# A change to a kernel

A Trainium2 kernel in raw Bass. Each change is traced through the code before it is run; then its result is given, and at the end why.

## The inputs

From the reference program:

~~~python
kernel_name = 'mk_cond_seq_d4_seqx_r2_e0ac37'
~~~

The reference program's inputs, by name, type and shape:

~~~text
x: float32 [32, 128, 512]
cond_256: float32 [32, 128]
L0_cond_weight: float32 [512]
L0_cond_bias: float32 [512]
L0_cond_lin_w: float32 [512, 128]
L0_cond_lin_b: float32 [512]
L1_cond_norm_w: float32 [512, 128]
L1_cond_up_w: float32 [4096, 512]
L1_cond_down_w: float32 [512, 2048]
L2_cond_Wd: float32 [128, 512]
L2_cond_bd: float32 [128]
L2_cond_Wu: float32 [512, 128]
L2_cond_bu: float32 [512]
L2_cond_Wdd: float32 [65536, 128]
L2_cond_bdd: float32 [65536]
L2_cond_Wdu: float32 [65536, 128]
L2_cond_bdu: float32 [65536]
L3_cond_attn_gamma_w: float32 [512, 128]
L3_cond_attn_beta_w: float32 [512, 128]
L3_cond_W_q: float32 [512, 512]
L3_cond_W_k: float32 [512, 512]
L3_cond_W_v: float32 [512, 512]
L3_cond_W_o: float32 [512, 512]
L3_cond_attn_alpha_w: float32 [512, 128]
L3_cond_ffn_gamma_w: float32 [512, 128]
L3_cond_ffn_beta_w: float32 [512, 128]
L3_cond_gate_w: float32 [2048, 512]
L3_cond_hidden_w: float32 [2048, 512]
L3_cond_out_w: float32 [512, 2048]
L3_cond_out_b: float32 [512]
L3_cond_ffn_alpha_w: float32 [512, 128]
~~~

## The kernel

This version passes the check below. Parts that the changes do not touch are left out, as marked.

~~~python
import concourse.bass as bass
from concourse import mybir
F32 = mybir.dt.float32
F32R = mybir.dt.float32r
BF16 = mybir.dt.bfloat16
ACT = mybir.ActivationFunctionType
ALU = mybir.AluOpType
AX = mybir.AxisListType
P = 128
NT = 32
D = 512
C = D // P
H = 128
FF = 2048
NH = 16
DH = D // NH
HC = P // DH
BN = 128
J = FF // 512
Q = FF // P
MAGIC = 1.5 * 2.0 ** 23
DELTA = 0.1
GK = 8
GI = P // 4
FLUSH = 4
# ... lines 26 to 31 left out
LOOP = 4
LN_EPS, RMS_EPS = 1e-5, 1e-6
class Tile:
    def __init__(self, m, off, unroll=LOOP, count=NT):
        self.m, self.off, self.unroll, self.count = m, off, unroll, count
    def __add__(self, k):
        return Tile(self.m, self.off + k, self.unroll, self.count)
    def __sub__(self, k):
        return self + (-k)
    @property
    def static(self):
        return isinstance(self.m, int)
    @property
    def i(self):
        return self.m * self.unroll + self.off
    @property
    def exists(self):
        return not self.static or 0 <= self.i < self.count
    def slot(self, n):
        assert self.unroll % n == 0
        return self.off % n
# ... lines 53 to 71 left out
def pipeline(eng, body, start, loop_from, rounds, end, unroll=LOOP, count=NT):
    for t in range(start, loop_from):
        body(Tile(0, t, unroll, count))
    with eng.Fori(0, rounds) as m:
        for u in range(unroll):
            body(Tile(m, loop_from + u, unroll, count))
    for t in range(loop_from + unroll * rounds, end):
        body(Tile(0, t, unroll, count))
class Plan:
    def __init__(self, nc, base, prefix):
        self.nc, self.at, self.prefix = nc, base, prefix
    def __call__(self, name, shape, dtype=F32):
        size = 2 if dtype == BF16 else 4
        n = 1
        for s in shape[1:]:
            n *= s
        t = self.nc.alloc_sbuf_tensor_at(f"{self.prefix}_{name}", list(shape), dtype, offset=self.at)
        self.at += (n * size + 31) // 32 * 32
        assert self.at <= self.nc.sbuf_usable_end, (name, self.at)
        return t
def product3(nc, out, a, b, first, last):
    nc.tensor.matmul(out, a[0], b[0], start=first, stop=False)
    nc.tensor.matmul(out, a[0], b[1], start=False, stop=False)
    return nc.tensor.matmul(out, a[1], b[0], start=False, stop=last)
def flat(ap):
    return ap.rearrange("p a b -> p (a b)")
def build(nc, a, out):
    bank = [nc.alloc_psum_tensor(f"bank{i}", [P, 512], F32) for i in range(8)]
    g = Shared()
    g.bank = bank
    g.gen_dram = nc.dram_tensor("gen_dram", (NT, P, 2 * D), F32).ap()
    g.row_dram = nc.dram_tensor("row_dram", (3, NT, D), F32).ap()
    g.x1_dram = nc.dram_tensor("x1_dram", (NT, P, D), F32).ap()
    g.x3_dram = nc.dram_tensor("x3_dram", (NT, P, D), F32).ap()
    base = (nc.sbuf_base + 31) // 32 * 32
    keep = Plan(nc, base, "keep")
    g.ident = keep("ident", [P, P])
    g.ident_bf = keep("ident_bf", [P, P], BF16)
    g.cond_f = keep("cond_f", [P, 5 * C, NT])
    small = keep("small", [P, 8])
    g.mean_w, g.half_neg, g.eps = small[:, 0:4], small[:, 4:5], small[:, 5:7]
    after_keep = keep.at
    g.end_at = (nc.sbuf_usable_end - 3 * D * 4 - 32) // 32 * 32
    g.down_q = keep("down_q", [P, Q, D], BF16)
    held = []
    def sem(name):
        held.append(nc.alloc_semaphore(name))
        return held[-1]
    g.landed = [sem(f"landed{k}") for k in range(4)]
    g.split_hi, g.split_lo = sem("split_hi"), sem("split_lo")
    g.parts = [sem(f"parts{k}") for k in range(4)]
    with nc.Block() as block:
        last_of_a = phase_a(nc, sem, g, a, Plan(nc, keep.at, "a"), block)
        last_of_b = phase_b(nc, sem, g, a, Plan(nc, after_keep, "b"), block, last_of_a)
        phase_c(nc, sem, g, a, Plan(nc, after_keep, "c"), out, block, last_of_b)
    nc.clear_and_free_semaphores(held)
class Shared:
    pass
def gens_of(t):
    first = (t.i - FIRST_GEN_TILE) * GENS_PER_TILE
    return list(range(max(0, first), min(GENS, first + GENS_PER_TILE))) if t.i >= FIRST_GEN_TILE else []
def phase_a(nc, sem, g, a, sb, block):
    bank = g.bank
    up_hi = sb("up_hi", [P, J, C, 2, 512], F32R)
    lo_at = sb.at
    up_lo = sb("up_lo", [P, J, C, 2, 512], F32R)
    up_raw = Plan(nc, lo_at, "a_raw")("up_raw", [P, J, C, 2, 512])
    hidden = sb("hidden", [P, FF])
    h_q = sb("h_q", [P, FF], BF16)
    ones = Plan(nc, sb.at, "a_early")("ones", [P, P])
    hq_t = sb("hq_t", [P, Q, P], BF16)
    x0 = [sb(f"x0_{i}", [P, D]) for i in range(LOOP)]
    h_hi = [sb(f"h_hi{i}", [P, C, P], F32R) for i in range(2)]
    h_lo = [sb(f"h_lo{i}", [P, C, P], F32R) for i in range(2)]
    x_t = [sb(f"x{i}", [P, D]) for i in range(2)]
    shift = [sb(f"shift{i}", [P, D]) for i in range(2)]
    w2 = sb("w2", [P, D])
    x_n = sb("x_n", [P, D])
    stats = [sb(f"stats{i}", [P, 13]) for i in range(LOOP)]
    quant = [sb(f"quant{i}", [P, 5]) for i in range(LOOP)]
    w_sum = quant[LOOP - 1]
    part_max = sb("part_max", [P, J])
    cond = sb("cond", [P, NT])
    assert sb.at <= nc.sbuf_usable_end - 16384
    g.late_at = (nc.sbuf_usable_end - 16384) // 32 * 32
    sb.at = g.late_at
    down_raw = [Plan(nc, sb.at + k * 8192, "a_early")(f"down_raw{k}", [P, Q // C, D]) for k in range(2)]
    ring = [sb(f"ring{i}", [P, GK, P]) for i in range(2)]
    stage = [sb(f"stage{i}", [P, GI, FLUSH * GK]) for i in range(2)]
    early = Plan(nc, lo_at - 2 * C * 2 * 512 * 4, "a_early")
# ... lines 162 to 165 left out
    assert early.at <= lo_at
# ... lines 167 to 171 left out
    s_const, s_ident = sem("a_const"), sem("a_ident")
    s_feature, s_feature_ready = sem("a_feature"), sem("a_feature_ready")
    s_row, s_row_tanh = sem("a_row"), sem("a_row_tanh")
    s_rowc, s_rows_stored = sem("a_rowc"), sem("a_rows_stored")
    s_wsum, s_wtotal, s_wq, s_again = sem("a_wsum"), sem("a_wtotal"), sem("a_wq"), [sem("a_again0"), sem("a_again1")]
    s_ring, s_gen, s_gen_out = [sem("a_ring0"), sem("a_ring1")], sem("a_gen"), sem("a_gen_out")
    s_gen_stored = [sem("a_gen_stored0"), sem("a_gen_stored1")]
    names = """stats meanvar vareps rstd0 xhat xw x0 ss ms rstd1 xn xn_t h_hi h_lo gate val gelu hid
        pmax amax clip deq inv scale q1 q2 q3 hqt y x1""".split()
    s = {n: sem("a_s_" + n) for n in names}
    second = (2, 3, 0, 1)
    def run(body, start=0):
        for t in range(start, NT):
            body(Tile(0, t))
# ... lines 186 to 189 left out
    def _(sp):
        def load_x(t):
            sp.dma_start(x_t[t.slot(2)][:, :], a["x"][t.i, :, :]).then_inc(s_x[t.slot(2)], 16)
        def load_down(k, done):
            sp.dma_start(down_raw[k % 2][:, :, :], a["down_t"][:, k * Q // C:(k + 1) * Q // C, :]).then_inc(done, 16)
# ... lines 195 to 199 left out
        def flush(n):
            sp.wait_ge(s_gen_out, FLUSH * (n + 1))
            per = P // (FLUSH * GK)
            at = n // per * P + n % per * FLUSH * GK
            for j in range(4):
                sp.dma_start(g.gen_dram[:, j * GI:(j + 1) * GI, at:at + FLUSH * GK],
# ... lines 206 to 211 left out
        def store(t):
            if t.exists:
                wait(sp, s["x1"], t, 1, 1)
                sp.dma_start(g.x1_dram[t.i, :, :], x0[t.slot(LOOP)][:, :]).then_inc(s_stored[t.slot(2)], 16)
        def body(t):
            n = t + 2
            if n.exists:
                wait(sp, s["x0"], t, 1, 1)
                load_x(n)
# ... lines 221 to 224 left out
            if t.i == 0:
                for k in (2, 3):
                    sp.wait_ge(s_wsum, k - 1)
                    load_down(k, g.parts[k])
            if t.i == 1:
                for k in (0, 1):
                    sp.wait_ge(s_wq, 4 + 3 * (k + 1))
                    load_down(k, s_again[k])
                sp.wait_ge(s_wq, 4 + 3 * 3)
                load_gen(0)
                load_gen(1)
            for i in gens_of(t):
                if i + 2 < GENS:
                    load_gen(i + 2)
                if i % FLUSH == FLUSH - 1:
                    flush(i // FLUSH)
        sp.dma_start(cond[:, :], a["cond_t"]).then_inc(s_cond, 16)
        sp.dma_start(row_w[:, :, :], a["row_w"]).then_inc(s_row_w, 16)
        for k in range(3):
            sp.dma_start(row3[:, k, :], a["rows"][k:k + 1, :].to_broadcast([NT, D])).then_inc(s_rows, 16)
# ... lines 245 to 254 stand in the diff
        run(body)
        def final():
            body(Tile(0, NT))
            store(Tile(0, NT - 1))
        end.sync = final
    @block.gpsimd
    def _(pool):
        nc.gpsimd.memset(g.half_neg, -0.5).then_inc(s_const, 1)
        nc.gpsimd.memset(g.eps[:, 0:1], LN_EPS).then_inc(s_const, 1)
        nc.gpsimd.memset(g.eps[:, 1:2], RMS_EPS).then_inc(s_const, 1)
        nc.gpsimd.memset(ones[:, :], 1.0).then_inc(s_const, 1)
        nc.gpsimd.memset(g.ident[:, :], 0.0).then_inc(s_const, 1)
        pool.wait_ge(s_const, 5)
        nc.gpsimd.affine_select(out=g.ident[:, :], in_=g.ident[:, :], compare_op=ALU.not_equal, fill=1.0,
                                base=0, pattern=[[-1, P]], channel_multiplier=1).then_inc(s_ident, 1)
        pool.wait_ge(s_ident, 1)
        nc.gpsimd.tensor_copy(g.ident_bf[:, :], g.ident[:, :]).then_inc(s_ident, 1)
        pool.wait_ge(s_w2, 16)
        nc.gpsimd.tensor_tensor(w2[:, :], w2[:, :], w2[:, :], ALU.mult).then_inc(s_w2_ready, 1)
        pool.wait_ge(s_w2_ready, 1)
        def body(t):
            t = t + 1
            if not t.exists:
                return
            st = stats[t.slot(LOOP)]
            wait(pool, s["meanvar"], t, 1, 1)
            nc.gpsimd.tensor_tensor(st[:, 8:9], st[:, 7:8], g.eps[:, 0:1], ALU.add).then_inc(s["vareps"], 1)
            wait(pool, s["vareps"], t, 1, 1)
            nc.gpsimd.tensor_tensor(st[:, 9:10], st[:, 8:9], g.half_neg, ALU.pow).then_inc(s["rstd0"], 1)
            wait(pool, s["xhat"], t, 1, 1)
            wait_slot(pool, s_stored, t - LOOP, 1)
            nc.gpsimd.tensor_tensor(x0[t.slot(LOOP)][:, :], x_t[t.slot(2)][:, :], w2[:, :], ALU.mult)\
# ... lines 287 to 289 left out
            nc.gpsimd.tensor_tensor(x0[t.slot(LOOP)][:, :], x0[t.slot(LOOP)][:, :], shift[t.slot(2)][:, :],
                                    ALU.add).then_inc(s["x0"], 1)
            wait(pool, s["ss"], t, 1, 1)
            nc.gpsimd.tensor_tensor(st[:, 11:12], st[:, 10:11], g.eps[:, 1:2], ALU.add)\
                .then_inc(s["ms"], 1)
            wait(pool, s["ms"], t, 1, 1)
            nc.gpsimd.tensor_tensor(st[:, 12:13], st[:, 11:12], g.half_neg, ALU.pow).then_inc(s["rstd1"], 1)
        run(body, -1)
    @block.scalar
    def _(act):
        def weights_hi(j):
            act.wait_ge(g.landed[j], 16)
# ... lines 302 to 307 stand in the diff
                wait(act, s["q2"], t - 1, 1, 1)
                nc.scalar.activation(hidden[:, j * 512:(j + 1) * 512], gate_bank[j % 2][:, :], ACT.Gelu)\
                    .then_inc(s["gelu"], 1)
        def gen_out(t, k):
            for i in gens_of(t)[k:k + 1]:
                n, q = divmod(i, FLUSH)
                act.wait_ge(s_gen, i + 1)
                if i == 0:
                    act.wait_ge(s_wq, W_QUANTIZED)
                if n >= 2 and q == 0:
                    act.wait_ge(s_gen_stored[n % 2], 16 * 4 * (n // 2))
                nc.scalar.activation(stage[n % 2][:, :, q * GK:(q + 1) * GK].rearrange("q i k -> q k i"),
                                     gen_bank[:, 0:GK * GI].rearrange("q (k i) -> q k i", k=GK),
                                     ACT.Copy, scale=DELTA).then_inc(s_gen_out, 1)
# ... lines 322 to 329 stand in the diff
                wait(act, s["x0"], n, 1, 1)
                wait(act, s["xn_t"], n - 1, 1, 1)
# ... lines 332 to 339 stand in the diff
            if n.exists:
# ... lines 341 to 346 stand in the diff
                wait(act, s["xn_t"], n, 1, 1)
                wait(act, s["val"], n - 2, J, J)
                if n.i == 0:
                    act.wait_ge(s_feature_ready, 1)
                for c in range(C):
# ... lines 352 to 357 stand in the diff
            gen_out(t, 4)
        act.wait_ge(s_row_tanh, 1)
        nc.scalar.activation(row_out[:, 0, :], row_out[:, 0, :], ACT.Tanh).then_inc(s_row_tanh, 1)
        for v in (1, 2):
            act.wait_ge(s_row, v + 1)
            nc.scalar.activation(row_out[:, v, :], bank[2 + v][0:NT, :], ACT.Copy).then_inc(s_rowc, 1)
# ... lines 364 to 369 stand in the diff
                .then_inc(s_shift[t], 16)
        run(body, -1)
        end.scalar = body
    @block.vector
    def _(dve):
        def conditions():
            dve.wait_ge(s_feature, 1)
            flat_f = g.cond_f[:, :, :].rearrange("p v b -> p (v b)")
            nc.vector.tensor_scalar(flat_f[:, 0:C * NT], bank[0][:, 0:C * NT], 1.0, None, ALU.add)
            nc.vector.tensor_copy(flat_f[:, C * NT:512], bank[0][:, C * NT:512])
            nc.vector.tensor_copy(flat_f[:, 512:5 * C * NT], bank[1][:, 0:C * NT]).then_inc(s_feature_ready, 1)
        def rows_first():
            dve.wait_ge(s_rows, 48)
            dve.wait_ge(s_row, 1)
            nc.vector.tensor_tensor(row_out[:, 0, :], bank[2][0:NT, :], row3[:, 2, :], ALU.add).then_inc(s_row_tanh, 1)
        def rows_last():
            dve.wait_ge(s_row_tanh, 2)
            nc.vector.tensor_tensor(row_out[:, 0, :], row_out[:, 0, :], row3[:, 1, :], ALU.add).then_inc(s_row_tanh, 1)
            dve.wait_ge(s_row_tanh, 3)
            nc.vector.tensor_tensor(row_out[:, 0, :], row_out[:, 0, :], row3[:, 0, :], ALU.mult).then_inc(s_rowc, 1)
            dve.wait_ge(s_rowc, 3)
# ... lines 391 to 400 stand in the diff
            dve.wait_ge(s_wq, 1)
            nc.vector.tensor_scalar(g.mean_w[:, 0:1], w_sum[:, C:C + 1], 1.0 / (D * FF), 1e-5, ALU.mult, ALU.max)\
                .then_inc(s_wq, 1)
            dve.wait_ge(s_wq, 2)
            nc.vector.reciprocal(g.mean_w[:, 1:2], g.mean_w[:, 0:1]).then_inc(s_wq, 1)
            nc.vector.tensor_scalar(g.mean_w[:, 2:3], g.mean_w[:, 0:1], 1.0 / 127.0, None, ALU.mult).then_inc(s_wq, 1)
        def ternary(i):
            k = second[i]
            quantized = g.down_q[:, k * Q // C:(k + 1) * Q // C, :].rearrange("p q d -> p (q d)")
            if i >= 2:
                dve.wait_ge(s_again[k], 16)
            dve.wait_ge(s_wq, 4 + 3 * i)
            nc.vector.tensor_scalar(raw(k), raw(k), g.mean_w[:, 1:2], MAGIC, ALU.mult, ALU.add).then_inc(s_wq, 1)
            dve.wait_ge(s_wq, 5 + 3 * i)
            nc.vector.tensor_scalar(raw(k), raw(k), MAGIC, 1.0, ALU.subtract, ALU.min).then_inc(s_wq, 1)
            dve.wait_ge(s_wq, 6 + 3 * i)
            nc.vector.tensor_scalar(quantized, raw(k), -1.0, None, ALU.max).then_inc(s_wq, 1)
        def weights_lo(j):
            dve.wait_ge(g.split_hi, j + 1)
            lo, hi, of = (w[:, j, :, :, :].rearrange("p c v f -> p (c v f)") for w in (up_lo, up_hi, up_raw))
            nc.vector.tensor_tensor(lo, of, hi.bitcast(F32), ALU.subtract).then_inc(g.split_lo, 1)
        def multiply(t, j):
            if t.exists:
                wait(dve, s["val"], t, J, j + 1)
                wait(dve, s["gelu"], t, J, j + 1)
                part = hidden[:, j * 512:(j + 1) * 512]
                nc.vector.tensor_tensor(part, val_bank[j % 2][:, :], part, ALU.mult).then_inc(s["hid"], 1)
                wait(dve, s["hid"], t, J, j + 1)
                nc.vector.tensor_reduce(part_max[:, j:j + 1], part, AX.X, ALU.max, apply_absolute_value=True)\
                    .then_inc(s["pmax"], 1)
        def token_stats(t):
            wait_slot(dve, s_x, t, 1)
            nc.vector.bn_stats(stats[t.slot(LOOP)][:, 0:6], x_t[t.slot(2)][:, :]).then_inc(s["stats"], 1)
        def layer_norm(t):
            st = stats[t.slot(LOOP)]
            wait(dve, s["rstd0"], t, 1, 1)
            nc.vector.tensor_scalar(x_t[t.slot(2)][:, :], x_t[t.slot(2)][:, :], st[:, 6:7], st[:, 9:10],
                                    ALU.subtract, ALU.mult).then_inc(s["xhat"], 1)
        def h_lower(t):
            wait(dve, s["h_hi"], t, 1, 1)
            for c in range(C):
                done = nc.vector.scalar_tensor_tensor(
                    h_lo[t.slot(2)][:, c, :], tr_bank[:, c * P:(c + 1) * P], seq_col(g.cond_f, c, t),
                    h_hi[t.slot(2)][:, c, :].bitcast(F32), ALU.mult, ALU.subtract)
            done.then_inc(s["h_lo"], 1)
        def residual(p):
            if p.exists:
                wait(dve, s["y"], p, 1, 1)
# ... lines 449 to 454 stand in the diff
            if n.exists:
                token_stats(n)
            if p.exists:
                qt = quant[p.slot(LOOP)]
                wait(dve, s["pmax"], p, J, J)
            if n.exists:
                wait(dve, s["stats"], n, 1, 1)
            if p.exists:
                nc.vector.tensor_reduce(qt[:, 0:1], part_max[:, :], AX.X, ALU.max).then_inc(s["amax"], 1)
# ... lines 464 to 481 stand in the diff
                nc.vector.tensor_scalar(hidden[:, :], hidden[:, :], qt[:, 4:5], MAGIC, ALU.mult, ALU.add)\
                    .then_inc(s["q1"], 1)
                wait(dve, s["q1"], p, 1, 1)
                wait(dve, s["hqt"], p - 1, 16, 16)
                nc.vector.tensor_scalar(h_q[:, :], hidden[:, :], MAGIC, 127.0, ALU.subtract, ALU.min)\
                    .then_inc(s["q2"], 1)
                wait(dve, s["q2"], p, 1, 1)
                nc.vector.tensor_scalar(h_q[:, :], h_q[:, :], -128.0, None, ALU.max).then_inc(s["q3"], 1)
# ... lines 490 to 527 stand in the diff
            residual(Tile(0, NT - 1))
        end.vector = final
    @block.tensor
    def _(pe):
        def features():
            pe.wait_ge(s_cond, 16)
            pe.wait_ge(s_row_w, 16)
            for v in range(3):
                nc.tensor.matmul(bank[2 + v][0:NT, :], cond[:, :], row_w[:, v, :], start=True, stop=True)\
                    .then_inc(s_row, 1)
            pe.wait_ge(s_weights, 16)
            for v in range(5):
                for c in range(C):
# ... lines 541 to 544 left out
        def up(t, j):
            if not t.exists:
                return
            if j == 0:
                wait(pe, s["h_lo"], t, 1, 1)
            if t.i == 0:
                pe.wait_ge(g.split_lo, j + 1)
            for what, v, out, free in (("gate", 1, gate_bank, "gelu"), ("val", 0, val_bank, "hid")):
                wait(pe, s[free], t, J, j - 1)
                for c in range(C):
                    lhs = [h[t.slot(2)][:, c, :] for h in (h_hi, h_lo)]
                    rhs = [w[:, j, c, v, :] for w in (up_hi, up_lo)]
                    done = product3(nc, out[j % 2][:, :], lhs, rhs, c == 0, c == C - 1)
                done.then_inc(s[what], 1)
        def transpose_x(t):
            wait(pe, s["xn"], t, 1, 1)
            wait(pe, s["h_lo"], t - 1, 1, 1)
            for c in range(C):
                done = nc.tensor.transpose(tr_bank[:, c * P:(c + 1) * P], x_n[:, c * P:(c + 1) * P], g.ident[:, :])
            done.then_inc(s["xn_t"], 1)
        def generate(t, k):
            for i in gens_of(t)[k:k + 1]:
                pe.wait_ge(s_ring[i % 2], 16 * (i // 2 + 1))
                if i:
                    pe.wait_ge(s_gen_out, i)
                for j in range(4):
                    done = nc.tensor.matmul(
                        gen_bank[j * NT:(j + 1) * NT, 0:GK * GI].rearrange("b (k i) -> b k i", k=GK),
                        cond[:, :], ring[i % 2][:, :, j * GI:(j + 1) * GI], start=True, stop=True)
                done.then_inc(s_gen, 1)
        def down(p):
            if p.exists:
                wait(pe, s["hqt"], p, 16, 16)
                wait(pe, s["x1"], p - 1, 1, 1)
                if p.i == 0:
                    pe.wait_ge(s_wq, W_QUANTIZED)
                for f in range(Q):
                    done = nc.tensor.matmul(y_bank[:, :], hq_t[:, f, :], g.down_q[:, f, :],
                                            start=(f == 0), stop=(f == Q - 1))
                done.then_inc(s["y"], 1)
        def body(t):
# ... lines 586 to 598 stand in the diff
            generate(t, 2)
            up(t, 3)
            generate(t, 3)
            down(p)
# ... lines 603 to 608 stand in the diff
    return end
def seq_col(cond_f, row, t):
    if t.static:
        return cond_f[:, row, t.i:t.i + 1]
    return cond_f[:, row, bass.ds(t.i, 1)]
def phase_b(nc, sem, g, a, sb, block, of_a):
    bank = g.bank
    HV = DH + 1
    scale = float(NH / D) ** 0.5
    wt_hi = sb("wt_hi", [P, 4, C, D], F32R)
    lo_at = sb.at
    wt_lo = sb("wt_lo", [P, 4, C, D], F32R)
    slot = (2, 3, 0, 1)
    wt_raw = Plan(nc, lo_at, "b_raw")("wt_raw", [P, 4, C, D])
    first_sb = Plan(nc, g.end_at, "b_first")
    late = Plan(nc, g.late_at, "b_late")
    base, base_b = late("base", [P, 2 * D]), late("base_b", [P, 2 * D])
    adapter_at = sb.at
# ... lines 627 to 629 left out
    assert sb.at == adapter_at + 2 * 2 * C * P * 4
# ... lines 631 to 635 left out
    x2 = [sb(f"x2_{i}", [P, D]) for i in range(LOOP)]
    stats = [sb(f"stats{i}", [P, 8]) for i in range(LOOP)]
    q_s, k_s = sb("q_s", [P, D]), sb("k_s", [P, D])
    v_s = [sb(f"v_s{i}", [P, NH, HV]) for i in range(LOOP)]
# ... lines 640 to 654 left out
    assert sb.at <= last.x3_at
    sb.at = last.x3_at
# ... lines 657 to 673 left out
    before, end_of_a = Tile(0, -1), Tile(0, NT)
    @block.sync
    def _(sp):
# ... lines 677 to 690 left out
        load(Tile(0, 0))
        sp.wait_ge(of_a.s["hid"], J * NT)
        sp.wait_ge(s_const, 16)
        sp.dma_start(bu[:, :], a["rows"][3:4, :].to_broadcast([P, D])).then_inc(s_const, 16)
        def load_weights(k):
            sp.dma_start(wt_raw[:, slot[k], :, :], a["attn_w"][k, :, :, :]).then_inc(g.landed[k], 16)
# ... lines 697 to 717 left out
    def _(pool):
        pool.wait_ge(s_base, 32)
        nc.gpsimd.tensor_scalar(base_b[:, :], base_b[:, :], DELTA, None, ALU.mult).then_inc(s_base_ready, 1)
        pool.wait_ge(s_base_ready, 1)
        nc.gpsimd.tensor_tensor(base[:, :], base[:, :], base_b[:, :], ALU.add).then_inc(s_base_ready, 1)
        pool.wait_ge(s_base_ready, 2)
        def add_base(n):
            if n.exists:
                wait_slot(pool, s_x1, n, 2)
                nc.gpsimd.tensor_tensor(adapter[n.slot(2)][:, :], adapter[n.slot(2)][:, :], base[:, :], ALU.add)\
                    .then_inc(s["adp"], 1)
        add_base(Tile(0, 0))
        pool.wait_ge(s_const, 32)
        def body(t):
            n, w = t + 1, t - 2
            if n.exists:
                wait_slot(pool, s_x1, n, 2)
                wait(pool, s["x2"], n - 1, 1, 1)
                nc.gpsimd.tensor_tensor(x1_bu[:, :], x1[n.slot(2)][:, :], bu[:, :], ALU.add).then_inc(s["x1bu"], 1)
            if n.exists:
                st = stats[n.slot(LOOP)]
                wait(pool, s["ss"], n, 1, 1)
                nc.gpsimd.tensor_tensor(st[:, 1:2], st[:, 0:1], g.eps[:, 1:2], ALU.add).then_inc(s["eps"], 1)
# ... lines 741 to 743 left out
            if w.exists:
                wait(pool, s["ya"], w, 1, 1)
                wait_slot(pool, s_stored, w - 2, 1)
                nc.gpsimd.tensor_tensor(x3[w.slot(2)][:, :], x2[w.slot(LOOP)][:, :], y_alpha[:, :], ALU.add)\
# ... lines 748 to 757 left out
    def _(act):
        def weights_hi(k):
            act.wait_ge(g.landed[k], 16 + 16)
            nc.scalar.activation(flat(wt_hi[:, slot[k], :, :]), flat(wt_raw[:, slot[k], :, :]), ACT.Copy)\
                .then_inc(g.split_hi, 1)
# ... lines 763 to 772 left out
        def body(t, fill=lambda i: None):
            n, v, w = t + 1, t - 1, t - 2
            st = stats[n.slot(LOOP)]
# ... lines 776 to 803 left out
            if n.exists:
                wait(act, s["x2"], n, 1, 1)
                wait(act, s["xnt_ps"], n - 1, 1, 1)
                nc.scalar.activation(x_n[:, :], x2[n.slot(LOOP)][:, :], ACT.Square, scale=D ** -0.5,
                                     accum_out=st[:, 0:1]).then_inc(s["ss"], 1)
            prob_out(v, 1)
            if n.exists:
                wait(act, s["rstd"], n, 1, 1)
                nc.scalar.activation(x_n[:, :], x2[n.slot(LOOP)][:, :], ACT.Copy, scale=st[:, 2:3])\
                    .then_inc(s["xn"], 1)
            if before_all:
                weights_hi(0)
            if t.exists:
                wait(act, s["kt_ps"], t, 1, 1)
                for r in range(HC):
                    rows = slice(r * DH, (r + 1) * DH)
# ... lines 820 to 840 left out
            if before_all:
                weights_hi(1)
                act.wait_ge(of_a.s["y"], NT)
                weights_hi(2)
                weights_hi(3)
        act.wait_ge(s_const, 16)
        act.wait_ge(of_a.s["hid"], J * NT)
# ... lines 848 to 852 left out
    def _(dve):
        def weights_lo(k):
            dve.wait_ge(g.split_hi, J + k + 1)
            nc.vector.tensor_tensor(flat(wt_lo[:, slot[k], :, :]), flat(wt_raw[:, slot[k], :, :]),
                                    flat(wt_hi[:, slot[k], :, :]).bitcast(F32), ALU.subtract).then_inc(g.split_lo, 1)
        def shift(t, c):
            if t.exists:
                score = b_score[:, :].rearrange("p (h k) -> p h k", h=HC)
                wait(dve, s["score"], t, C, c + 1)
                nc.vector.tensor_reduce(top[c % 2][:, :], score, AX.X, ALU.max).then_inc(s["top"], 1)
# ... lines 863 to 867 left out
        def normalize(t, half):
            if t.exists:
# ... lines 870 to 874 left out
                nc.vector.tensor_tensor(o_s[:, half * 8:half * 8 + 8, :], o[:, :, 0:DH],
                                        inv[half][:, :].unsqueeze(2).to_broadcast([P, NH // 2, DH]), ALU.mult)\
                    .then_inc(s["o"], 1)
        def body(t, fill=lambda i: None):
# ... lines 879 to 890 left out
            if n.exists:
                wait(dve, s["up_ps"], n, 1, 1)
                wait(dve, s["x1bu"], n, 1, 1)
                wait(dve, s["x3"], n - LOOP, 1, 1)
                nc.vector.tensor_tensor(x2[n.slot(LOOP)][:, :], b_row[:, :], x1_bu[:, :], ALU.add)\
# ... lines 896 to 905 left out
            if t.exists:
                wait(dve, s["k_hi"], t, 1, 1)
                for r in range(HC):
                    rows = slice(r * DH, (r + 1) * DH)
# ... lines 910 to 914 left out
                nc.vector.tensor_copy(v_s[t.slot(LOOP)][:, :, 0:DH], b_qv[:, :].rearrange("p (h d) -> p h d", d=DH))\
# ... lines 916 to 923 left out
            if w.exists:
# ... lines 925 to 927 left out
                nc.vector.tensor_tensor(y_alpha[:, :], b_row[:, :], alpha[w.slot(2)][:, :], ALU.mult)\
# ... lines 929 to 936 left out
    def _(pe):
        def transpose4(src, dst, done):
            for c in range(C):
                last = nc.tensor.transpose(dst[:, c * P:(c + 1) * P], src[:, c * P:(c + 1) * P], g.ident[:, :])
            last.then_inc(done, 1)
        def project(k, t, lhs, dst, done):
            if t.static and t.i == 0:
                pe.wait_ge(g.split_lo, J + k + 1)
# ... lines 945 to 963 left out
        def attend(t, c):
            if t.exists:
# ... lines 966 to 971 left out
                for h in range(HC):
                    at = (c % 2 * HC + h) * HV
                    last = nc.tensor.matmul(b_o[:, at:at + HV], prob_t[c % 2][:, h, :],
                                            v_s[t.slot(LOOP)][:, c * HC + h, :], start=True, stop=True)
# ... lines 976 to 1039 left out
        pe.wait_ge(of_a.s["hid"], J * NT)
        pe.wait_ge(of_a.s["gelu"], J * NT)
# ... lines 1042 to 1046 left out
def phase_c(nc, sem, g, a, sb, out, block, last):
# ... lines 1048 to 1050 left out
    w_hi = sb("w_hi", [P, Q, 2, C, P], F32R)
    lo_at = sb.at
    w_lo = sb("w_lo", [P, Q, 2, C, P], F32R)
    w_raw = Plan(nc, lo_at, "c_raw")("w_raw", [P, Q, 2, C, P])
# ... lines 1055 to 1062 left out
    assert sb.at <= last.x3_at
    sb.at = last.x3_at
# ... lines 1065 to 1067 left out
    assert sb.at <= last.ada_at
    sb.at = last.ada_at
    spare = Plan(nc, sb.at, "c_final")
# ... lines 1071 to 1079 left out
    first = Tile(0, 0, 2, TILE_GROUPS)
# ... lines 1081 to 1083 left out
    first_rounds = [Tile(0, t) for t in range(LAST_ROUNDS, NT + 2)]
    final = Tile(0, TILE_GROUPS - 1, 2, TILE_GROUPS)
    s_outb = sem("c_outb")
    earlier = J + 4
# ... lines 1088 to 1109 left out
    def before(t, j):
        return (t, j - 1) if j else (t - 1, Q - 1)
    @block.sync
    def _(sp):
        def load_x(t, q):
            wait(sp, s["xn"], t, GROUP, q)
            sp.dma_start(x_in[:, :], g.x3_dram[t.i * GROUP + q, :, :]).then_inc(s_in, 16)
        def load_down(t, j):
            wait(sp, s["d_lo"], t, Q, j - 1)
# ... lines 1119 to 1126 left out
        def load_weights(j):
            if j >= 4:
                sp.wait_ge(g.landed[j % 4], 16 * ((earlier + j) // 4))
            sp.dma_start(w_raw[:, j, :, :, :], a["ffn_w"][j, :, :, :, :]).then_inc(g.landed[j % 4], 16)
# ... lines 1131 to 1133 left out
        for q in range(GROUP):
            sp.dma_start(x_first[q][:, :], g.x3_dram[q, :, :]).then_inc(g.parts[q], 16)
# ... lines 1136 to 1147 left out
        def body(t):
            n, p = t + 1, t - 1
            if n.exists and t.exists:
                load_x(n, 0)
            for j in range(Q):
# ... lines 1153 to 1155 left out
                if t.static and t.i == 0 and j + 5 < Q:
                    load_weights(j + 5)
                q = prep_at(j, 2)
                if t.exists and n.exists and q is not None and q + 1 < GROUP:
                    load_x(n, q + 1)
# ... lines 1161 to 1163 left out
                if t.static and t.i == final.i and j == 0:
                    wait(sp, s["hid"], t - 1, Q, Q)
                    for r in range(GROUP):
                        tile = final.i * GROUP + r
                        sp.dma_start(final_res[r][:, :], g.x3_dram[tile, :, :]).then_inc(g.parts[r], 16)
                        sp.dma_start(final_alpha[r][:, :], g.row_dram[2, tile, :].unsqueeze(0).to_broadcast([P, D]))\
                            .then_inc(g.parts[r], 16)
# ... lines 1171 to 1180 left out
    def _(pool):
        def rstd(t, q):
            st = stats[q]
            wait(pool, s["ss"], t, GROUP, q + 1)
            nc.gpsimd.tensor_tensor(st[:, 1:2], st[:, 0:1], g.eps[:, 1:2], ALU.add).then_inc(s["eps"], 1)
            wait(pool, s["eps"], t, GROUP, q + 1)
            nc.gpsimd.tensor_tensor(st[:, 2:3], st[:, 1:2], g.half_neg[:, :], ALU.pow).then_inc(s["rstd"], 1)
        def body(t):
            n = t + 1
            for j in range(Q):
                if t.exists:
                    wait(pool, s["d_hi"], t, Q, j + 1)
# ... lines 1193 to 1195 left out
                if q is not None:
                    pool.wait_ge(s_outb, 16)
                    pool.wait_ge(g.parts[q], 32 + 32)
# ... lines 1199 to 1201 left out
                    nc.gpsimd.tensor_tensor(x_in[:, :], final_alpha[q][:, :], out_b[:, :], ALU.mult)\
                        .then_inc(s_final, 1)
                    pool.wait_ge(s_final, 2 * q + 1)
                    nc.gpsimd.tensor_tensor(final_res[q][:, :], final_res[q][:, :], x_in[:, :], ALU.add)\
# ... lines 1206 to 1215 left out
    def _(act):
        def weights_hi(j):
            act.wait_ge(g.landed[j % 4], 16 * ((earlier + j) // 4 + 1))
            nc.scalar.activation(w_hi[:, j, :, :, :].rearrange("p v c f -> p (v c f)"),
                                 w_raw[:, j, :, :, :].rearrange("p v c f -> p (v c f)"), ACT.Copy)\
                .then_inc(g.split_hi, 1)
        def body(t):
            n = t + 1
            for j in range(Q):
                if t.exists:
                    wait(act, s["gate"], t, Q, j + 1)
                    wait(act, s["s_lo"], t, Q, j)
                    nc.scalar.activation(prod[:, :], b_gate[:, :], ACT.Silu).then_inc(s["silu"], 1)
                    wait(act, s_down[j % 2], t, 16 * Q // 2, 16 * (j // 2 + 1))
                    wait(act, s["out"], t, Q, j - 1)
                    nc.scalar.activation(d_hi[j % 2][:, :], d_raw[j % 2][:, :], ACT.Copy).then_inc(s["d_hi"], 1)
                if t.static and t.off == 0 and j + 2 < Q:
                    weights_hi(j + 2)
                if t.exists:
                    wait(act, s["prod"], t, Q, j + 1)
# ... lines 1236 to 1239 left out
                if q is not None:
# ... lines 1241 to 1245 left out
                    nc.scalar.activation(x_n, x_in[:, :], ACT.Square, scale=D ** -0.5,
                                         accum_out=stats[q][:, 0:1]).then_inc(s["ss"], 1)
# ... lines 1248 to 1253 left out
                if q is not None:
# ... lines 1255 to 1261 left out
                    if q == 0:
                        wait(act, s["hid"], n - 2, Q, Q)
# ... lines 1264 to 1273 left out
        def first_squares(i):
            for q in (2 * i, 2 * i + 1) if i < 2 else ():
                act.wait_ge(g.parts[q], 16 + 16)
                nc.scalar.activation(ada_first[q], x_first[q][:, :], ACT.Square, scale=D ** -0.5,
                                     accum_out=stats[q][:, 0:1]).then_inc(s["ss"], 1)
            if i == 2:
                act.wait_ge(last.s["v_ps"], NT)
                weights_hi(0)
                weights_hi(1)
# ... lines 1283 to 1288 left out
    def _(dve):
        def weights_lo(j):
            dve.wait_ge(g.split_hi, earlier + j + 1)
            lo, hi, raw = (w[:, j, :, :, :].rearrange("p v c f -> p (v c f)") for w in (w_lo, w_hi, w_raw))
            nc.vector.tensor_tensor(lo, raw, hi.bitcast(F32), ALU.subtract).then_inc(g.split_lo, 1)
        def body(t):
            n, p = t + 1, t - 1
            for j in range(Q):
                if t.exists:
                    wait(dve, s["hid"], t, Q, j + 1)
                    wait(dve, s["silu"], t, Q, j + 1)
                    nc.vector.tensor_tensor(prod[:, :], b_hid[:, :], prod[:, :], ALU.mult).then_inc(s["prod"], 1)
                    wait(dve, s["s_hi"], t, Q, j + 1)
                    nc.vector.tensor_tensor(s_lo[j % 2][:, :], prod[:, :], s_hi[j % 2][:, :].bitcast(F32),
                                            ALU.subtract).then_inc(s["s_lo"], 1)
                if p.exists and not t.exists and j == 0:
                    wait(dve, s["out"], p, Q, Q)
                    dve.wait_ge(s_final, 2 * GROUP)
                    for q in range(GROUP):
                        wait(dve, s_stored[q], p, 16, 0)
                        nc.vector.tensor_tensor(y[q][:, :], b_out[q][:, :], final_alpha[q][:, :], ALU.mult)\
                            .then_inc(s["ya"], 1)
                        wait(dve, s["ya"], p, GROUP, q + 1)
                        nc.vector.tensor_tensor(y[q][:, :], y[q][:, :], final_res[q][:, :], ALU.add)\
                            .then_inc(s["yx"], 1)
                if p.exists and t.exists and j == 0:
                    dve.wait_ge(s_outb, 16)
                    wait(dve, s["out"], p, Q, Q)
                    for q in range(GROUP):
                        wait(dve, s_stored[q], p, 16, 0)
                        nc.vector.tensor_tensor(y[q][:, :], b_out[q][:, :], out_b[:, :], ALU.add)\
                            .then_inc(s["yb"], 1)
                if t.static and t.off == 0 and j + 2 < Q:
                    weights_lo(j + 2)
                q = final_at(j)
                if p.exists and t.exists and q is not None:
                    wait(dve, s_res[q % 2], p, 16 * GROUP, 32 * (q // 2 + 1))
                    wait(dve, s["yb"], p, GROUP, q + 1)
                    nc.vector.tensor_tensor(y[q][:, :], y[q][:, :], alpha[q % 2][:, :], ALU.mult).then_inc(s["ya"], 1)
                    wait(dve, s["ya"], p, GROUP, q + 1)
                    nc.vector.tensor_tensor(y[q][:, :], y[q][:, :], x_res[q % 2][:, :], ALU.add)\
# ... lines 1330 to 1336 left out
        def first_x_n(i):
            if i == 2:
                for q in range(GROUP):
                    wait(dve, s["rstd"], first, GROUP, q + 1)
                    nc.vector.tensor_scalar(x_first[q][:, :], x_first[q][:, :], stats[q][:, 2:3], None, ALU.mult)\
                        .then_inc(s["xn"], 1)
                weights_lo(0)
        def first_u_lo(q):
# ... lines 1345 to 1347 left out
            here = slice(q * P, (q + 1) * P)
# ... lines 1349 to 1358 left out
    def _(pe):
        def down(t, j):
            if not t.exists:
                return
            wait(pe, s["s_lo"], t, Q, j + 1)
            wait(pe, s["d_lo"], t, Q, j + 1)
            if j == 0:
                wait(pe, s["yb"], t - 1, GROUP, GROUP)
            for q in range(GROUP):
                done = product3(nc, b_out[q][:, :], [x[j % 2][:, q * P:(q + 1) * P] for x in (s_hi, s_lo)],
                                [x[j % 2][:, :] for x in (d_hi, d_lo)], j == 0, j == Q - 1)
            done.then_inc(s["out"], 1)
        def body(t):
            n = t + 1
            for j in range(Q):
                if t.exists:
# ... lines 1375 to 1378 left out
                    for v, what, dst, free in ((0, "gate", b_gate, "silu"), (1, "hid", b_hid, "prod")):
                        wait(pe, s[free], t, Q, j)
# ... lines 1381 to 1389 left out
                if n.exists and q is not None:
                    wait(pe, s["xn"], n, GROUP, q + 1)
                    wait(pe, s["ada"], n, GROUP, q)
                    for c in range(C):
                        done = nc.tensor.transpose(b_tr[:, c * P:(c + 1) * P], x_n[:, c * P:(c + 1) * P],
                                                   g.ident[:, :])
                    done.then_inc(s["xnt"], 1)
        def first_transpose(q):
# ... lines 1398 to 1400 left out
            for c in range(C):
                here = slice(c * P, (c + 1) * P)
                done = nc.tensor.transpose(b_first[q][:, here], x_first[q][:, here], g.ident[:, :])
# ... lines 1404 to 1414 left out
def arrange(i):
# ... lines 1416 to 1420 left out
    def one(w):
        return w.reshape(Q, P, C, P).transpose(0, 3, 2, 1)
    return {
# ... lines 1424 to 1430 left out
        "up_t": i["L1_cond_up_w"].reshape(2, J, 512, C, P).transpose(1, 4, 3, 0, 2),
# ... lines 1432 to 1440 left out
        "out_t": i["L3_cond_out_w"].T.reshape(Q, P, D),
# ... lines 1442 to 1456 left out
~~~

## The check

Each version is built for the chip and then run in the instruction-level simulator with its race detector on. The run must end, and the outputs must be finite and agree with the reference within bounds. A version can fail by a data race, a semaphore race, a deadlock, NaN or inf, wrong values, a read of memory that it has not written, or a refusal by the build. The simulator fills memory that was never written with NaN and refuses most reads of bytes that still belong to an earlier tile.

## Change 1, to the kernel above

~~~diff
--- before.py
+++ after.py
@@ -245,10 +245,10 @@
         load_x(Tile(0, 0))
         sp.dma_start(w2[:, :], a["rows"][0:1, :].to_broadcast([P, D])).then_inc(s_w2, 16)
         sp.dma_start(feature_w[:, :, :], a["feature_w"]).then_inc(s_weights, 16)
-        for j in range(2):
-            sp.dma_start(up_raw[:, j, :, :, :], a["up_t"][j, :, :, :, :]).then_inc(g.landed[j], 16)
-        load_x(Tile(0, 1))
-        for j in range(2, J):
+        for j in range(J):
+            if j == 1:
+                load_x(Tile(0, 1))
+                sp.wait_ge(s_rows_stored, 16)
             sp.dma_start(up_raw[:, j, :, :, :], a["up_t"][j, :, :, :, :]).then_inc(g.landed[j], 16)
         for k in range(2):
             load_down(k, g.parts[k])
@@ -302,6 +302,12 @@
             nc.scalar.activation(up_hi[:, j, :, :, :].rearrange("p c v f -> p (c v f)"),
                                  up_raw[:, j, :, :, :].rearrange("p c v f -> p (c v f)"), ACT.Copy)\
                 .then_inc(g.split_hi, 1)
+        def magnitude(k):
+            part = slice(k * Q // C, (k + 1) * Q // C)
+            act.wait_ge(g.parts[k], 16)
+            nc.scalar.activation(g.down_q[:, part, :].rearrange("p q d -> p (q d)"),
+                                 down_raw[k % 2][:, :, :].rearrange("p q d -> p (q d)"), ACT.Abs,
+                                 accum_out=w_sum[:, k:k + 1]).then_inc(s_wsum, 1)
         def gelu_block(t, j):
             if t.exists:
                 wait(act, s["gate"], t, J, j + 1)
@@ -322,8 +328,6 @@
         def body(t):
             n = t + 1
             st = stats[n.slot(LOOP)]
-            if t.i == 0:
-                weights_hi(2)
             gelu_block(t, 0)
             gen_out(t, 0)
             if n.exists:
@@ -332,8 +336,6 @@
                 nc.scalar.activation(x_n[:, :], x0[n.slot(LOOP)][:, :], ACT.Square, scale=D ** -0.5,
                                      accum_out=st[:, 10:11])\
                     .then_inc(s["ss"], 1)
-            if t.i == -1:
-                weights_hi(1)
             if t.i == 0:
                 weights_hi(3)
             gelu_block(t, 1)
@@ -341,6 +343,10 @@
                 wait(act, s["rstd1"], n, 1, 1)
                 nc.scalar.activation(x_n[:, :], x0[n.slot(LOOP)][:, :], ACT.Copy, scale=st[:, 12:13])\
                     .then_inc(s["xn"], 1)
+            if t.i in (0, 1):
+                magnitude(2 * t.i)
+            if t.i == 1:
+                magnitude(3)
             gen_out(t, 1)
             gelu_block(t, 2)
             if n.exists:
@@ -352,6 +358,10 @@
                     done = nc.scalar.activation(h_hi[n.slot(2)][:, c, :], tr_bank[:, c * P:(c + 1) * P],
                                                 ACT.Copy, scale=seq_col(g.cond_f, c, n))
                 done.then_inc(s["h_hi"], 1)
+            if t.i == -1:
+                weights_hi(2)
+            if t.i == 0:
+                magnitude(1)
             gen_out(t, 2)
             gelu_block(t, 3)
             gen_out(t, 3)
@@ -364,6 +374,7 @@
         act.wait_ge(s_rowc, 4)
         act.dma_start(g.row_dram.rearrange("v b d -> b v d"), row_out[:, :, :]).then_inc(s_rows_stored, 16)
         weights_hi(0)
+        weights_hi(1)
         act.wait_ge(s_rows_stored, 16)
         for t in range(2):
             act.dma_start(shift[t][:, :], g.row_dram[0, t, :].unsqueeze(0).to_broadcast([P, D]))\
@@ -391,10 +402,6 @@
             nc.vector.tensor_tensor(row_out[:, 0, :], row_out[:, 0, :], row3[:, 1, :], ALU.add).then_inc(s_rowc, 1)
         def raw(k):
             return down_raw[k % 2][:, :, :].rearrange("p q d -> p (q d)")
-        def magnitude(k):
-            dve.wait_ge(g.parts[k], 16)
-            nc.vector.tensor_reduce(w_sum[:, k:k + 1], raw(k), AX.X, ALU.add, apply_absolute_value=True)\
-                .then_inc(s_wsum, 1)
         def mean():
             dve.wait_ge(s_wtotal, 1)
             nc.vector.tensor_reduce(w_sum[:, C:C + 1], gen_bank[:, 0:C], AX.X, ALU.add).then_inc(s_wq, 1)
@@ -449,6 +456,9 @@
                 wait(dve, s["deq"], p, 1, 1)
                 nc.vector.scalar_tensor_tensor(x0[p.slot(LOOP)][:, :], y_bank[:, :], quant[p.slot(LOOP)][:, 2:3],
                                                x0[p.slot(LOOP)][:, :], ALU.mult, ALU.add).then_inc(s["x1"], 1)
+        def dequantize(p):
+            qt = quant[p.slot(LOOP)]
+            nc.vector.tensor_tensor(qt[:, 2:3], qt[:, 1:2], g.mean_w[:, 2:3], ALU.mult).then_inc(s["deq"], 1)
         def body(t, fill=lambda: None):
             n, p = t + 1, t - 1
             st = stats[n.slot(LOOP)]
@@ -464,18 +474,14 @@
             if n.exists:
                 nc.vector.bn_aggr(st[:, 6:8], st[:, 0:6]).then_inc(s["meanvar"], 1)
             if t.i == 0:
-                magnitude(0)
-                magnitude(1)
                 weights_lo(2)
             if p.exists:
                 wait(dve, s["amax"], p, 1, 1)
                 nc.vector.tensor_scalar(qt[:, 1:2], qt[:, 0:1], 1e-5, None, ALU.max).then_inc(s["clip"], 1)
                 wait(dve, s["clip"], p, 1, 1)
                 nc.vector.reciprocal(qt[:, 3:4], qt[:, 1:2]).then_inc(s["inv"], 1)
-                if t.i == 1:
-                    mean()
-                    dve.wait_ge(s_wq, 4)
-                nc.vector.tensor_tensor(qt[:, 2:3], qt[:, 1:2], g.mean_w[:, 2:3], ALU.mult).then_inc(s["deq"], 1)
+                if t.i != 1:
+                    dequantize(p)
                 wait(dve, s["inv"], p, 1, 1)
                 nc.vector.tensor_scalar(qt[:, 4:5], qt[:, 3:4], 127.0, None, ALU.mult).then_inc(s["scale"], 1)
                 wait(dve, s["scale"], p, 1, 1)
@@ -490,38 +496,35 @@
             residual(p - 1)
             if n.exists:
                 layer_norm(n)
-            if t.i == 1:
-                ternary(0)
             multiply(t, 0)
             if t.i == 0:
                 weights_lo(3)
+            multiply(t, 1)
             if t.i == 1:
+                mean()
+                dve.wait_ge(s_wq, 4)
+                dequantize(p)
+                ternary(0)
                 ternary(1)
-            multiply(t, 1)
-            if t.i == 0:
-                magnitude(2)
+            multiply(t, 2)
+            if n.exists:
+                h_lower(n)
             if t.i == 1:
                 ternary(2)
-            multiply(t, 2)
-            if n.exists:
-                h_lower(n)
-            if t.i == 0:
-                magnitude(3)
-            if t.i == 1:
                 ternary(3)
             fill()
             multiply(t, 3)
         first_tile = Tile(0, 0)
+        token_stats(first_tile)
         rows_first()
-        conditions()
-        token_stats(first_tile)
         wait(dve, s["stats"], first_tile, 1, 1)
         nc.vector.bn_aggr(stats[0][:, 6:8], stats[0][:, 0:6]).then_inc(s["meanvar"], 1)
         rows_last()
         layer_norm(first_tile)
+        conditions()
         weights_lo(0)
+        h_lower(first_tile)
         weights_lo(1)
-        h_lower(first_tile)
         run(body)
         def final(fill):
             body(Tile(0, NT), fill)
@@ -586,13 +589,13 @@
             n, p = t + 1, t - 1
             up(t, 0)
             generate(t, 0)
+            up(t, 1)
+            generate(t, 1)
             if t.i == 1:
                 pe.wait_ge(s_wsum, C)
                 pe.wait_ge(s_const, 4)
                 nc.tensor.matmul(gen_bank[:, 0:C], ones[:, :], w_sum[:, 0:C], start=True, stop=True)\
                     .then_inc(s_wtotal, 1)
-            up(t, 1)
-            generate(t, 1)
             up(t, 2)
             if n.exists:
                 transpose_x(n)
@@ -603,6 +606,7 @@
             generate(t, 4)
         features()
         pe.wait_ge(s_ident, 2)
+        pe.wait_ge(s_feature_ready, 1)
         transpose_x(Tile(0, 0))
         run(body)
         end.tensor = body
~~~

### Trace

1. Hunks, in order.
   - SP preamble: `load_x(Tile(0, 1))` and a new wait on `s_rows_stored` now precede `up_raw[1]`.
   - ACT: `magnitude(k)` arrives. It reads `down_raw[k % 2]`, writes `g.down_q` and `w_sum[:, k]`, and increments `s_wsum`.
   - ACT order: `weights_hi(1)` goes to the preamble, `weights_hi(2)` to the end of t=-1. Magnitude 0 and 1 run in t=0, 2 and 3 in t=1.
   - DVE: `magnitude` is removed. `dequantize` is split out. In t=1, `mean()`, `dequantize(p)` and ternary 0, 1 come after `multiply(t, 1)`, and ternary 2, 3 after `h_lower`. The preamble is reordered.
   - PE: the `ones` matmul into `gen_bank` moves behind `up(t, 1)` and `generate(t, 1)`. A wait on `s_feature_ready` precedes `transpose_x(Tile(0, 0))`.

2. Does SP's new wait close a cycle? `s_rows_stored` comes from ACT's DMA, which needs `s_rowc` 4. DVE gets there through `token_stats(0)` (x tile 0 is already issued), `rows_first`, `bn_aggr` and `rows_last`. PE's row matmuls need only `cond` and `row_w`. None of them needs `up_raw[1]`. ACT's `weights_hi(1)` comes after its own row DMA. No cycle.

3. Preamble of DVE and PE. `conditions()` waits `s_feature` 1, which PE raises in `features()`. PE then waits `s_feature_ready` 1. `layer_norm(0)` before it needs `rstd0`, from Pool, which needs `meanvar` and `w2`. `weights_lo(0)` needs `split_hi` 1, `h_lower(0)` needs `h_hi(0)`, and `weights_lo(1)` needs `split_hi` 2. ACT raises 1 and 2 before `run(body, -1)` and reaches `h_hi(0)` without needing any `lo` part. All are met.

4. `up_hi[2]` is written earlier, over the early region, which starts at `lo_at - 2 * C * 2 * 512 * 4`, that is `up_hi[2:4]`. Could `feature_w` or the row buffers still be read? ACT has waited `s_rows_stored` 16 in its preamble, and `act.wait_ge(s_feature_ready, 1)` in the n.i == 0 block before `weights_hi(2)`. Both groups of readers are finished. The exact early allocations are left out.

5. ACT magnitude. `down_q` part k is [P, 4, 512] BF16 and the input [P, 4, 512] F32, so counts agree. Both are in SBUF, and `accum_out` is F32 [P,1]. The Trainium skill's ScalarE page lists abs among the functions in every table set, and the accumulator adds fp32 results. The later reader and writer of `down_q` is DVE's ternary. Its order is `s_wsum` 4, PE matmul, `s_wtotal`, `mean()`, ternary. The same chain replaces DVE's lost wait on `g.parts[2]` and `g.parts[3]`.

6. `down_raw` reuse. SP loads k=2 after `s_wsum` 1 and k=3 after `s_wsum` 2, and ACT's magnitudes run 0, 1, 2, 3. `s_wq` is 4 after `mean()`, then 7, 10, 13, 16. SP reloads k=0 at 7 and k=1 at 10, then loads the ring at 13. Ring 0 and 1 take 8192 bytes, exactly `down_raw[0]`, whose last reader is ternary(2), done at 13. The stages overlap `down_raw[1]`, and ACT waits `W_QUANTIZED` first. Ordered.

7. Deadlock in t=1? ACT reaches magnitudes 2 and 3 after `gelu_block(1, 1)` and `xn(2)`. SP's loads of k=2 and 3 need only `s_wsum` 2, raised in t=0. DVE reaches `mean()` after `multiply(1, 1)`. PE reaches the matmul after `up(1, 1)`, whose val needs `hid` 4. Would a `generate(1, 1)` block it on the ring? The old code had `generate(1, 0)` ahead of the matmul while ring data need `s_wq` 13, so a nonempty `gens_of` at t=1 would have hung the passing version; it is empty. After that, `ternary(2)` needs `s_again[0]` (after 7) and `ternary(3)` needs `s_again[1]` (after 10). `h_lower(2)` needs `h_hi(2)`, which needs PE's `transpose_x(2)` after `up(1, 2)`, which needs `hid` 5. All progress.

8. Dequantize. For t=1, p=0, `qt[:, 2:3]` is read only by `residual(0)` in t=2, behind `deq`. `clip` was waited on earlier in the body. `w_sum` is `quant[3]`, reused at t=4, long after. Closed.

9. Who else depended on where `mean()` stood? The PE matmul reads `ones`, placed by `Plan(nc, sb.at, "a_early")("ones", [P, P])`. The next line is `hq_t = sb("hq_t", [P, Q, P], BF16)` at that same `sb.at`. So `ones` (512 bytes per partition) is the first 512 of `hq_t`'s 4096 bytes, i.e. `hq_t[:, 0:2, :]`.

10. When is `hq_t` first written? `s["hqt"]` rises by 16 per tile, so the writer is a DMA that moves `h_q` to `hq_t`, after `q3(p)`. ACT's and PE's bodies are fully printed and hold no such DMA. The likely place is SP's body, lines 221 to 224, ahead of the `t.i == 0` and `t.i == 1` blocks; they are left out. For p=0 its data is ready at DVE's `q3(0)` in t=1.

11. Before the change, DVE in t=1 ran `mean()` (which waits `s_wtotal` 1), then `q1(0)`, `q2(0)`, `q3(0)`. So `q3(0)` implied that PE had finished reading `ones`. Now DVE runs `q1(0)` to `q3(0)`, `layer_norm(2)`, `multiply(1, 0)`, `multiply(1, 1)` and only then `mean()`. `q3(0)` no longer implies `s_wtotal`.

12. Does another printed line restore the order? SP's `s_wq` waits of t=1 stand after the hidden lines. The new spot in PE makes it tighter: PE first runs `up(1, 1)`, whose gate bank needs `gelu(0, 3)`, and then waits `s_wsum` 4, after two ACT passes over 2048 elements. Moreover `gelu_block(1, 0)` waits `q2(0)`, and ACT reaches magnitude 2 only after that block. So the read of `ones` waits for `q2(0)`, and nothing makes the `hq_t` write wait for the read. The transpose probably lands first and the sum is then taken with quantized activations in place of 1.0.

13. Remaining: `gen_bank` is rewritten by `generate` only after the ring is loaded, behind `s_wq` 13, so after `mean()` read it. `weights_hi(3)` and `weights_lo(3)` keep their order.

14. Weighing: the waits, counts and buffers of the moved magnitude and ternary work hold. The lost order is between the DMA write of `hq_t` for tile 0 and PE's read of `ones` on the same bytes. It holds on every schedule, because no semaphore path joins the two. The unseen part is the DMA line itself; a wait there on `s_wtotal`, or on something raised behind it such as `s_wq`, would be needed to save it, and the old code had no need of one. The forecast is that the race detector reports this pair, before any wrong mean could reach the outputs.

Verdict before the run: it fails with a data race (chance of passing: 7 in 100).

### Result

The version failed with a data race.

~~~text
RaceCondition: Single-core race (core 0)
READ(a_early_ones_60) without proper synchronization with prior op WRITE(a_hq_t_61) that updates a_s_hqt to 16, but this READ only waited on a_s_hqt >= 0. The prior op is SDMA packets on HWDGE queue of SP (qSPDynamicHW) engines 0,1,2,3,4,5,6,7,8,9,10,11,12,13,14,15 (#21 on engine 0).
Prior Instruction I-125 :  SP DmaTransposeAnt wait:S[a_s_q3]>=1 out=[dt.bfloat16@a_hq_t_61_set:[[2048, 128], [128, 16], [1, 128]]] in=[dt.bfloat16@a_h_q_59_set:[[2048, 128], [1, 2048]]] tile_src_rows=16 tile_src_cols=128  update:S[a_s_hqt]+=16
Current Instruction I-4120 :  PE Matmult wait:S[a_const]>=4 out=[dt.float32@bank6_set:[[512, 128], [1, 4]]] in=[dt.float32@a_quant3_83_set:[[5, 128], [1, 4]], dt.float32@a_early_ones_60_set:[[128, 128], [1, 128]]] start_tensor_calc=True stop_tensor_calc=True tile_size=(128, 128) tile_position=(0, 0)  update:S[a_wtotal]++1
~~~

## Trying a fix

Steps 9 to 12 already found this. `a_early_ones_60` is the matmul's stationary operand, I-4120, waiting only `a_const` >= 4; I-125 writes `a_hq_t_61` over it after `a_s_q3` >= 1. A wait before `q3(0)` would deadlock: magnitude 2 needs `layer_norm(2)`. `ones` instead needs bytes rewritten only after `mean()`: `x0[3]`.

~~~diff
--- before.py
+++ after.py
@@ -139,7 +139,7 @@
     hidden = sb("hidden", [P, FF])
     h_q = sb("h_q", [P, FF], BF16)
-    ones = Plan(nc, sb.at, "a_early")("ones", [P, P])
     hq_t = sb("hq_t", [P, Q, P], BF16)
     x0 = [sb(f"x0_{i}", [P, D]) for i in range(LOOP)]
+    ones = Plan(nc, sb.at - D * 4, "a_early")("ones", [P, P])
     h_hi = [sb(f"h_hi{i}", [P, C, P], F32R) for i in range(2)]
     h_lo = [sb(f"h_lo{i}", [P, C, P], F32R) for i in range(2)]
~~~

Pool first writes `x0[3]` after `xhat` of tile 3, which DVE raises in t=2, after `mean()` waited `s_wtotal`. That orders the write behind PE's read. `ones` takes 512 of the last slot's 2048 bytes, so no space is added and no count changes. The remaining risk is a fault in the moved ternary work or a left-out user of that slot; the traced waits there hold, so passing is likely. Chance of passing: 89 in 100.

The patched version passed the check.

The run confirms the placement in the simulator; the patched version was not run on a chip. It cures the fault: no wait is added, and every moved line of the change stays, so nothing is given up. The cause says "waiting only `a_const` >= 4", but `pe.wait_ge(s_wsum, C)` stands before it on PE. The deadlock claimed for an earlier wait was not run. A wait on `s_wtotal` in front of the left-out DMA, which step 14 names, was not tried.

## Why change 1 failed

The rule that decides the case comes from the race detector's message: a matmul's read of bytes that a DMA also writes needs a wait that orders it against the write. In the passing kernel DVE ran `mean()`, with its `dve.wait_ge(s_wtotal, 1)`, before the `q3` of tile 0, so the first write of `hq_t` came behind PE's read of `ones`.

A chip could be harmed too: the Trainium skill's architecture page calls unsynchronised access by parallel engines a real hazard, and the matmul could take activations for 1.0 (not run).

The trace in hindsight. The forecast was right. Steps 9 to 11 decided it and hold. Step 10 inferred a DMA on SP inside left-out lines, which the message confirms. Step 14 left open a hidden wait on `s_wtotal`; the reported race shows that no such wait orders the pair. Step 12's "The transpose probably lands first" agrees with the message, which names the write as the prior op. Step 4 rested partly on left-out early allocations. Step 5 wrongly calls DVE's ternary a reader of `down_q`: `ternary` reads `raw(k)` and only writes `down_q`; the reader is PE's `down`, which waits `W_QUANTIZED`. Its order still holds. The patched version keeps the moved magnitude and ternary work examined in steps 4 to 8, and the simulator raised nothing against it.

To carry over. When a consumer's wait moves later on an engine, list every buffer that shares bytes with the operands of the work it waited for. Check that the first write of each overlay is still ordered after that work, by this wait or by another path.
